# A change to a kernel

A Trainium2 kernel in raw Bass. Each change is traced through the code before it is run; then its result is given, and at the end why.

## The inputs

From the reference program:

~~~python
kernel_name = 'mk_xattn_ffn_d2_seqx_r8_7dc8a7'
~~~

The reference program's inputs, by name, type and shape:

~~~text
x: float32 [4, 256, 256]
itok_BxS_13_99985: int32 [4, 256]
ctx_2048: float32 [4, 256, 256]
itok_BxS_0_1023: int32 [4, 256]
L0_ffn_router_w: float32 [16, 256]
L0_ffn_w_gate: float32 [16, 256, 176]
L0_ffn_w_up: float32 [16, 256, 176]
L0_ffn_w_down: float32 [16, 176, 256]
L0_ffn_sh_gate: float32 [256, 704]
L0_ffn_sh_up: float32 [256, 704]
L0_ffn_sh_down: float32 [704, 256]
L0_ffn_sh_gate_w: float32 [256, 1]
L1_xattn_W_kvc: float32 [256, 64]
L1_xattn_W_dq: float32 [256, 96]
L1_xattn_W_uq: float32 [96, 2048]
L1_xattn_W_qr: float32 [96, 1024]
L1_xattn_W_uk: float32 [64, 2048]
L1_xattn_W_kr: float32 [64, 64]
L1_xattn_W_uv: float32 [64, 2048]
L1_xattn_W_o: float32 [2048, 256]
L1_ffn_w_gate: float32 [1024, 256]
L1_ffn_w_up: float32 [1024, 256]
L1_ffn_w_down: float32 [256, 1024]
~~~

## The kernel

This version passes the check below. Parts that the changes do not touch are left out, as marked.

~~~python
from contextlib import ExitStack
import numpy as np
import concourse.bass as bass
from concourse import mybir
F32 = mybir.dt.float32
F32R = mybir.dt.float32r
BF16 = mybir.dt.bfloat16
I32 = mybir.dt.int32
U32 = mybir.dt.uint32
ALU = mybir.AluOpType
ACT = mybir.ActivationFunctionType
AX_X = mybir.AxisListType.X
P = 128
BANK = 512
B, S, D = 4, 256, 256
N = B * S
NT = N // P
TB = S // P
KD = D // P
HALF = N // 2
NE0 = B
PER_EXPERT = 12500 // NE0
E, TOPK = 16, 4
I_MOE, I_SH = 176, 704
C_SH = -(-I_SH // P)
C_MOE = E * I_MOE // P
NCH = C_SH + C_MOE
GRP = 16
NGRP = C_MOE * P // GRP
H, HD, R, KVC, QC = 16, 128, 64, 64, 96
NPAIR = H // 2
LOOKBACK = 8
NEG = -1e30
SM_SCALE = float(np.float32(1.0) / np.sqrt(np.float32(HD + R)))
FI = 1024
NF = FI // P
QB = 128.0
EPS = 1e-5
ROUND = 12582912.0
K_ID = 0
K_ONE = K_ID + P
K_COS = K_ONE + P
K_SIN = K_COS + 2 * S
# ... lines 44 to 51 stand in the diff
def build(nc, x_d, tok_d, seg_d, ctxT_d, router_d, gu_d, dn_d, kvc_d, dq_d, uq_d, uk_d, uv_d, qr_d, qrs_d,
          kr_d, wo_d, bit_d, const_d, out_d):
    comb_scr = nc.dram_tensor("comb_scratch", (E, I_MOE // GRP, N), F32, kind="Internal").ap()
    ctx = ExitStack()
    with ctx:
        def sb(name, shape, dt=F32, scope=ctx):
            return scope.enter_context(nc.sbuf_tensor(name, shape, dt))
        def sem(name):
            return ctx.enter_context(nc.semaphore(name))
        bank = [ctx.enter_context(nc.psum_tensor(f"bank{i}", [P, BANK], F32)) for i in range(8)]
        X = sb("X", [P, NT, D])
        const = sb("const", [P, K_END])
        ident = const[:, K_ID:K_ID + P]
        ones = const[:, K_ONE:K_ONE + P]
        cos2 = const[:, K_COS:K_COS + 2 * S]
        sin1 = const[:, K_SIN:K_SIN + S]
        keyix = const[:, K_KEY:K_KEY + S]
# ... lines 69 to 75 stand in the diff
        seg = sb("seg", [P, NT], I32)
        segf = sb("segf", [P, 2, NT])
        ge = sb("ge", [P, 3, NT])
        pick = sb("pick", [P, NE0, NT])
        stats = sb("stats", [P, NT, 6])
        mv = sb("mv", [P, 4, NT, 2])
        vare = sb("vare", [P, 4, NT])
        rstd = sb("rstd", [P, 4, NT])
        hn = sb("hn", [P, 2, D])
        dq_hi = sb("dq_hi", [P, KD, QC], F32R)
        dq_lo = sb("dq_lo", [P, KD, QC], F32R)
        rw = sb("rw", [P, KD, E + P])
        rw_hi = sb("rw_hi", [P, KD, E + P], F32R)
        rw_lo = sb("rw_lo", [P, KD, E + P], F32R)
# ... lines 90 to 107 left out
        m.update(place(2048,
                       {"ctxT": ([P, KD, N], F32)},
# ... lines 110 to 127 left out
        wo, bits, ctxT, bias, H_hi, H_lo, xr, K_hi, K_lo, V_hi, V_lo = [m[k] for k in (
            "wo bits ctxT bias H_hi H_lo xr K_hi K_lo V_hi V_lo").split()]
        aq_hi, aq_lo, bq_hi, bq_lo, vo_hi, vo_lo = [m[k] for k in "aq_hi aq_lo bq_hi bq_lo vo_hi vo_lo".split()]
# ... lines 131 to 149 left out
        with last:
# ... lines 151 to 160 left out
            F = sb("F", [P, 2, FI], F32, last)
# ... lines 162 to 171 left out
        with first:
            ctx_hi = sb("ctx_hi", [P, KD, N], F32R, first)
            ctx_lo = sb("ctx_lo", [P, KD, N], F32R, first)
# ... lines 175 to 187 left out
            with one:
# ... lines 189 to 191 left out
                asel = sb("asel", [P, 2, D], F32, one)
# ... lines 193 to 201 left out
        with moe:
# ... lines 203 to 215 left out
            logit = sb("logit", [P, NT, E], F32, moe)
            rmax = sb("rmax", [P, NT], F32, moe)
            prob = sb("prob", [P, NT, E], F32, moe)
            rsum = sb("rsum", [P, NT], F32, moe)
            top8 = sb("top8", [P, NT, 8], F32, moe)
            topix = sb("topix", [P, NT, 8], U32, moe)
            onehot = sb("onehot", [P, NT, TOPK, E], F32, moe)
            comb = sb("comb", [P, NT, E], F32, moe)
            combT = sb("combT", [E, N], F32, moe)
        xin = [sem(f"xin{i}") for i in range(2)]
        ctxin = [sem(f"ctxin{i}") for i in range(KD)]
        wq_in = [sem(f"win{i}") for i in range(4)]
        guin = [sem(f"guin{i}") for i in range(2)]
        dnin = [sem(f"dnin{i}") for i in range(2)]
# ... lines 230 to 238 stand in the diff
         gate_p, up_p, gs_a, gu_v, hid_v, hh_a, hl_v, down_p, x2_v, bsm_v, btot_g, bsc_v, bt_a, bc_v, bits_a,
         sf_v, bias_v) = [sem(n) for n in (
             "lg_v z_p sg_a sg_v rsh_v rex_a cmb_v cbt_p cbt_v cbw gh_a gl_g dh_a dl_g "
             "gate_p up_p gs_a gu_v hid_v hh_a hl_v down_p x2_v bsm_v btot_g bsc_v bt_a bc_v bits_a "
             "sf_v bias_v").split()]
        (ht3_p, ht3_a, ht3_v, qc_p, qc_a, qc_v, ab_p, rot_v, qm_v, qa_g, qh_a, ql_g, s_p, sm_v, nm_v, ex_a, rc_v,
         pn_g, pn_a, pt_p, ph_a, pl_v, o_p, oh_a, ol_v, y_p, x3_v) = [sem(n) for n in (
             "ht3_p ht3_a ht3_v qc_p qc_a qc_v ab_p rot_v qm_v qa_g qh_a ql_g s_p sm_v nm_v ex_a rc_v "
             "pn_g pn_a pt_p ph_a pl_v o_p oh_a ol_v y_p x3_v").split()]
        (had_a, hads_a, xa_v, xi_v, xs_v, xr_v, xt_p, xq_a, dg_v, db_p, db_a, bg_p, bu_p, bt_v, bs_a, bh_v, bhh_a,
         bhl_g, f_p, f1_a, ff_v, fm_v, fsc_v, fr_a, fc_v, ft_p, ft_a, fo_p, x4_v, outd) = [sem(n) for n in (
             "had_a hads_a xa_v xi_v xs_v xr_v xt_p xq_a dg_v db_p db_a bg_p bu_p bt_v bs_a bh_v bhh_a "
             "bhl_g f_p f1_a ff_v fm_v fsc_v fr_a fc_v ft_p ft_a fo_p x4_v outd").split()]
# ... lines 252 to 279 left out
            return 6 if t < TB else t % 2
        def prep_bank(u):
            return 2 + (u % 2 if u < EARLY else u % 4)
        def last_prep(u):
            return max((w for w in range(u) if prep_bank(w) == prep_bank(u)), default=None)
        def split3(eng, out, w_hi, w_lo, m_hi, m_lo, first, last, **kw):
            eng.matmul(out, w_hi, m_hi, start=first, stop=False, **kw)
            eng.matmul(out, w_hi, m_lo, start=False, stop=False, **kw)
            return eng.matmul(out, w_lo, m_hi, start=False, stop=last, **kw)
        @block.sync
# ... lines 290 to 297 stand in the diff
            sp.dma_start(dq[:, :, :], dq_d).then_inc(wq_in[0], 16)
            sp.dma_start(uq[:, :, :], uq_d).then_inc(wq_in[1], 16)
            sp.dma_start(uk[:, :, :], uk_d).then_inc(wq_in[1], 16)
            sp.dma_start(qr[:, :, :], qr_d).then_inc(wq_in[2], 16)
            sp.dma_start(qrs[:, :, :], qrs_d).then_inc(wq_in[2], 16)
            sp.dma_start(uv[:, :, :], uv_d).then_inc(wq_in[3], 16)
            sp.dma_start(wo[:, :, :], wo_d).then_inc(wq_in[3], 16)
            def load_gu(c):
                if c >= 2:
                    sp.wait_ge(gh_a, c - 1)
                    sp.wait_ge(gl_g, c - 1)
                sp.dma_start(gu_raw[:, c % 2, :], gu_d[c]).then_inc(guin[c % 2], 16)
            def load_dn(c):
                if c >= 2:
                    sp.wait_ge(dh_a, c - 1)
                    sp.wait_ge(dl_g, c - 1)
                sp.dma_start(dn_raw[:, c % 2, :], dn_d[c]).then_inc(dnin[c % 2], 16)
            def load_comb(r):
                if r == 0:
                    sp.wait_ge(cbw, 16)
                if r >= 2:
                    sp.wait_ge(hid_v, 2 * (C_SH + r - 1))
                src = comb_scr.rearrange("e g n -> (e g) n")[r * (P // GRP):(r + 1) * (P // GRP), :]
                sp.dma_start(combB[:, r % 2, :], src.unsqueeze(1).to_broadcast([P // GRP, GRP, N])
                             ).then_inc(cbin[r % 2], 16)
            def load_bits(i):
                if i == 0:
                    sp.wait_ge(pfree_v, NPREP)
                else:
                    sp.wait_ge(bt_a, i)
                sp.dma_start(bw[:, :], bit_d[i]).then_inc(bwin[i], 16)
# ... lines 329 to 333 left out
            for c in range(NCH):
# ... lines 335 to 337 left out
                if c == 3:
                    sp.wait_ge(cbt_v, 2)
                    sp.dma_start(comb_scr, combT[:, :].unsqueeze(1).to_broadcast([E, I_MOE // GRP, N])
                                 ).then_inc(cbw, 16)
                    load_comb(0)
                    load_comb(1)
                if c >= C_SH and 2 + c - C_SH < C_MOE:
                    load_comb(2 + c - C_SH)
                if c in (8, 12):
                    load_bits(c // 4 - 1)
            for t in range(NT):
                sp.wait_ge(x4_v, t + 1)
                sp.dma_start(out_d[t * P:(t + 1) * P, :], X[:, t, :]).then_inc(outd, 16)
            sp.wait_ge(outd, 16 * NT)
        @block.gpsimd
# ... lines 353 to 371 stand in the diff
                    lo(kvc_lo[:, :, :], kvc[:, :, :], kvc_hi[:, :, :])
                    lo(kr_lo[:, :, :], kr[:, :, :], kr_hi[:, :, :])
                    lo(dq_lo[:, :, :], dq[:, :, :], dq_hi[:, :, :]).then_inc(wsp_g, 1)
                if t == 2:
                    pool.wait_ge(wsp_a, 2)
                    lo(aq_lo[:, :, R:3 * R], qr[:, :, :], aq_hi[:, :, R:3 * R])
                if t == 3:
                    lo(bq_lo[:, :, :], qrs[:, :, :], bq_hi[:, :, :]).then_inc(wsp_g, 1)
            for z in range(4):
                u = PREP.index(("K", z // 2, z % 2, 1))
                pool.wait_ge(pfree_v, u + 1)
                pool.tensor_tensor(kA[:, z % 2, :], kA[:, z % 2, :], kB[:, z % 2, :], ALU.add).then_inc(kk_g, 1)
# ... lines 384 to 389 left out
                pool.tensor_tensor(dn_lo[:, c % 2, :], dn_raw[:, c % 2, :], dn_hi[:, c % 2, :].bitcast(F32),
                                   ALU.subtract).then_inc(dl_g, 1)
            lo_gu(0)
            for c in range(NCH):
                if c + 1 < NCH:
                    lo_gu(c + 1)
                lo_dn(c)
                if c in (6, 10, 14):
                    i = (c - 6) // 4
                    pool.wait_ge(bsm_v, i + 1)
# ... lines 400 to 406 stand in the diff
            def share01(i):
                r = i % 2
                pool.wait_ge(rc_v, 2 * i + 1)
                if i >= 1:
                    pool.wait_ge(ql_g, i)
                pool.tensor_tensor(pr[:, r, 0:2, :], pr[:, r, 0:2, :],
                                   srec[:, r, 0:2].unsqueeze(2).to_broadcast([P, 2, S]), ALU.mult).then_inc(pn_g, 1)
            def q_add(i):
                r = i % 2
                pool.wait_ge(rot_v, i + 1)
# ... lines 417 to 421 left out
                pool.tensor_tensor(Q[R:P, r, 0:S], Q[R:P, r, 0:S], rot[R:P, r, :], ALU.add).then_inc(qa_g, 1)
                pool.wait_ge(qa_g, 2 * i + 1)
                pool.tensor_tensor(Q[0:R, r, S:2 * S], Q[0:R, r, S:2 * S], rot[0:R, r, :], ALU.add
# ... lines 425 to 428 left out
                pool.tensor_tensor(Q_lo[:, i % 2, :], Q[:, i % 2, :], Q_hi[:, i % 2, :].bitcast(F32), ALU.subtract
                                   ).then_inc(ql_g, 1)
            for i in range(SLOTS):
                if 0 <= i - 1 < PAIRS:
                    q_lo(i - 1)
                if 0 <= i - 3 < PAIRS:
                    share01(i - 3)
                if i < PAIRS:
                    q_add(i)
                if side(i + 1, "turn") is not None:
# ... lines 439 to 445 stand in the diff
                n, c = divmod(v, NF)
                pool.tensor_tensor(hp_lo[n][:, c, :], hp[:, v % 2, :], hp_hi[n][:, c, :].bitcast(F32), ALU.subtract
# ... lines 448 to 456 stand in the diff
                act.wait_ge(ctxin[k], 16)
                copy(ctx_hi[:, k, :], ctxT[:, k, :]).then_inc(cx_a, 1)
            act.wait_ge(rin, 16)
            copy(rw_hi[:, :, :], rw[:, :, :]).then_inc(rw_a, 1)
            def hi1(t):
                act.wait_ge(hT_p, t + 1)
                if t >= 2:
                    act.wait_ge(mm1_p, 2 * (t - 1))
                copy(hT_hi[:, t % 2, :, :], bank[0][:, 0:D].rearrange("p (k q) -> p k q", k=KD)
                     ).then_inc(hT_a, 1)
            def silu1(t):
                act.wait_ge(sel_v, NE0 * (t + 1))
                if t >= 2:
                    act.wait_ge(gpr_v, t - 1)
                act.activation(asil[:, t % 2, :], asel[:, t % 2, :], ACT.Silu).then_inc(sil_a, 1)
            def hi2(t):
                act.wait_ge(gT_p, t + 1)
                if t >= 2:
                    act.wait_ge(mm2_p, 2 * (t - 1))
# ... lines 476 to 491 left out
            def prepare(u):
# ... lines 493 to 506 left out
                if unit[0] == "M":
                    src = b[0:QC, :].rearrange("p (j s c) -> p j s c", s=2, c=KVC)
                    js = slice(4 * unit[1], 4 * unit[1] + 4)
                    copy(aq_hi[:, js, 0:R], src[:, :, 0, :])
                    copy(aq_hi[:, js, 3 * R:4 * R], src[:, :, 1, :]).then_inc(pevac_a, 1)
                if unit[0] == "VO":
                    copy(vo_hi[:, 2 * unit[1]:2 * unit[1] + 2, :], b[:, :].rearrange("p (j d) -> p j d", j=2)
                         ).then_inc(pevac_a, 1)
            for i in range(-1, NT + 5):
                if 0 <= i - 1 < NT:
                    hi2(i - 1)
                if 0 <= i + 1 < NT:
                    hi1(i + 1)
                if 0 <= i < NT:
                    silu1(i)
                if 0 <= i - 4 < NT:
                    hi_h(i - 4, ht2_p, ht2_a, bank[6])
                if i in (3, 4):
# ... lines 525 to 530 stand in the diff
                act.wait_ge(guin[c % 2], 16 * (c // 2 + 1))
                if c >= 2:
                    act.wait_ge(up_p, 2 * (c - 1))
                copy(gu_hi[:, c % 2, :], gu_raw[:, c % 2, :]).then_inc(gh_a, 1)
            def hi_dn(c):
                act.wait_ge(dnin[c % 2], 16 * (c // 2 + 1))
                if c >= 2:
                    act.wait_ge(down_p, 2 * (c - 1))
                copy(dn_hi[:, c % 2, :], dn_raw[:, c % 2, :]).then_inc(dh_a, 1)
            act.wait_ge(pfree_v, NPREP)
            hi_gu(0)
# ... lines 542 to 628 left out
            for i in range(SLOTS):
                if side(i - 1, "turn") is not None:
                    hi_h(side(i - 1, "turn"), ht3_p, ht3_a, bank[1][:, S:2 * S])
                if side(i - 1, "queries") is not None:
# ... lines 633 to 690 left out
        def _(pe):
# ... lines 692 to 707 left out
            def product1(t, b0, w_hi, w_lo, ready, free, done):
                pe.wait_ge(ready, t + 1)
                for z in range(2):
                    if t >= 1:
                        pe.wait_ge(free, NE0 * (t - 1) + 2 * z + 2)
                    cols = slice(z * BANK, (z + 1) * BANK)
                    for k in range(KD):
                        out = bank[b0 + z][:, :]
                        pe.matmul(out, w_hi[:, t % 2, k, :], ctx_hi[:, k, cols], start=(k == 0), stop=False)
                        pe.matmul(out, w_hi[:, t % 2, k, :], ctx_lo[:, k, cols], start=False, stop=False)
                        e = pe.matmul(out, w_lo[:, t % 2, k, :], ctx_hi[:, k, cols], start=False, stop=(k == KD - 1))
                    e.then_inc(done, 1)
            def turn3(t, ready, free, done, bk):
# ... lines 721 to 725 left out
                e.then_inc(done, 1)
            def route(t):
                pe.wait_ge(ht2_v, t + 1)
                for k in range(KD):
                    tile = slice(t * P, (t + 1) * P)
                    e = split3(pe, bank[7][:, t * E:(t + 1) * E], H_hi[:, k, tile], H_lo[:, k, tile],
                               rw_hi[:, k, 0:E], rw_lo[:, k, 0:E], k == 0, k == KD - 1)
                e.then_inc(rt_p, 1)
            def prepare(u):
                unit, b = PREP[u], bank[prep_bank(u)]
                if last_prep(u) is not None:
                    pe.wait_ge(pfree_v, last_prep(u) + 1)
                if unit[0] == "kvT":
                    pe.wait_ge(sel_v, NE0 * NT)
                    pe.wait_ge(wsp_g, 1)
                    cols = slice(unit[1] * HALF, (unit[1] + 1) * HALF)
                    for k in range(KD):
                        e = split3(pe, b[:, :], kvc_hi[:, k, :], kvc_lo[:, k, :], ctx_hi[:, k, cols],
                                   ctx_lo[:, k, cols], k == 0, k == KD - 1)
                elif unit[0] == "K":
                    _, eo, n, ab = unit
                    pe.wait_ge(x1_v, NE0 * NT)
# ... lines 748 to 755 left out
                                         ident[0:KVC, 0:KVC])
                elif unit[0] == "M":
                    pe.wait_ge(wq_in[1], 32)
                    for x in range(8):
                        h = 8 * unit[1] + x
                        e = pe.matmul(b[0:QC, x * KVC:(x + 1) * KVC], uq[:, h, :], uk[:, h, :], start=True, stop=True)
                else:
                    pe.wait_ge(wq_in[3], 32)
                    for x in range(4):
                        h = 4 * unit[1] + x
# ... lines 766 to 772 stand in the diff
                    pe.wait_ge(cx_v, 1)
                    pe.wait_ge(cx_g, 1)
                if 0 <= i < NT:
                    product1(i, 2, hT_hi, hT_lo, hT_v, sel_v, mm1_p)
                if 0 <= i - 1 < NT:
                    turn2(i - 1)
                if 0 <= i + 1 < NT:
                    turn1(i + 1)
                if 0 <= i - 2 < NT:
                    product1(i - 2, 4, gT_hi, gT_lo, gT_v, x1_v, mm2_p)
                if 0 <= i - 4 < NT:
                    turn3(i - 4, hn2_v, ht2_v, ht2_p, bank[6])
                if i - 5 == 0:
                    pe.wait_ge(rw_v, 1)
# ... lines 787 to 792 left out
            def shared_gate(n):
                for k in range(KD):
                    cols = slice(n * HALF, (n + 1) * HALF)
                    e = split3(pe, bank[4 + n][:, :], rw_hi[:, k, E:E + P], rw_lo[:, k, E:E + P], H_hi[:, k, cols],
# ... lines 797 to 821 left out
            def turn_comb(v):
# ... lines 823 to 825 left out
                for t in range(NT):
                    e = turn(bank[2 * (v % 2) + t // 4][0:E, (t % 4) * P:(t % 4 + 1) * P], comb[:, t, :])
# ... lines 828 to 830 left out
            pe.wait_ge(ht2_v, NT)
# ... lines 832 to 855 left out
            def queries(i):
# ... lines 857 to 868 left out
                if side(i - 1, "turn") is not None:
                    pe.wait_ge(ht3_v, side(i - 1, "turn") + 1)
                if side(i - 1, "queries") is not None:
# ... lines 872 to 932 left out
            for i in range(SLOTS):
# ... lines 934 to 945 left out
                if side(i, "turn") is not None:
                    pe.wait_ge(rot_v, i + 1)
                    turn3(side(i, "turn"), hn3_v, ht3_v, ht3_p, bank[1][:, S:2 * S])
                if side(i, "queries") is not None:
# ... lines 950 to 953 left out
            def products(v):
# ... lines 955 to 958 left out
                for g in range(2):
                    if before is not None:
# ... lines 961 to 1018 left out
        def _(dve):
            links = [0]
            def link(ins):
                links[0] += 1
                ins.then_inc(ch_v, 1)
                dve.wait_ge(ch_v, links[0])
            def lo(out, in_, hi):
                return dve.tensor_tensor(out, in_, hi.bitcast(F32), ALU.subtract)
            def copy(out, in_):
                return dve.tensor_copy(out, in_)
            def moments(l, t):
                link(dve.bn_stats(stats[:, t, :], X[:, t, :]))
                link(dve.bn_aggr(mv[:, l, t, :], stats[:, t, :]))
            def normal(out, l, t):
                return dve.tensor_scalar(out, X[:, t, :], mv[:, l, t, 0:1], rstd[:, l, t:t + 1], ALU.subtract,
                                         ALU.mult)
            dve.wait_ge(xin[0], 16)
            moments(0, 0)
            dve.tensor_scalar(vare[:, 0, 0:1], mv[:, 0, 0, 1:2], EPS, None, ALU.add).then_inc(ln_v, 1)
            dve.wait_ge(tin, 32)
            for e_ in range(3):
                link(dve.tensor_scalar(ge[:, e_, :], tok[:, :], float((e_ + 1) * PER_EXPERT), None, ALU.is_ge))
            dve.tensor_scalar(pick[:, 0, :], ge[:, 0, :], -1.0, 1.0, ALU.mult, ALU.add)
            dve.tensor_tensor(pick[:, 1, :], ge[:, 0, :], ge[:, 1, :], ALU.subtract)
            dve.tensor_tensor(pick[:, 2, :], ge[:, 1, :], ge[:, 2, :], ALU.subtract)
# ... lines 1044 to 1055 stand in the diff
            def lo1(t):
# ... lines 1057 to 1076 stand in the diff
                dve.tensor_tensor(gpr[:, t % 2, :], asil[:, t % 2, :], asel[:, t % 2, :], ALU.mult
                                  ).then_inc(gpr_v, 1)
            def lo2(t):
# ... lines 1080 to 1091 stand in the diff
            def lo_h(t, ta, tv, bk):
                dve.wait_ge(ta, t + 1)
                tile = slice(t * P, (t + 1) * P)
                lo(H_lo[:, :, tile], bk[:, 0:D].rearrange("p (k q) -> p k q", k=KD),
                   H_hi[:, :, tile]).then_inc(tv, 1)
            def prepare(u):
                unit, b = PREP[u], bank[prep_bank(u)]
                if unit[0] == "K":
                    _, eo, n, ab = unit
                    dve.wait_ge(pps_p, u + 1)
                    if ab == 0:
# ... lines 1103 to 1110 left out
                    dve.tensor_tensor(dst[:, n, :].rearrange("p (b s) -> p b s", b=2),
                                      b[:, :].rearrange("p (b s) -> p b s", b=2),
                                      table.unsqueeze(1).to_broadcast([P, 2, S]), ALU.mult).then_inc(pfree_v, 1)
                    return
                dve.wait_ge(pevac_a, NCOPIED[u])
                if unit[0] == "kvT":
                    cols = slice(unit[1] * HALF, (unit[1] + 1) * HALF)
                    link(lo(kvT_lo[:, cols], b[0:KVC, :], kvT_hi[:, cols]))
                    dve.engine_nop().then_inc(kvT_v, 1)
                if unit[0] == "M":
                    src = b[0:QC, :].rearrange("p (j s c) -> p j s c", s=2, c=KVC)
                    js = slice(4 * unit[1], 4 * unit[1] + 4)
                    lo(aq_lo[:, js, 0:R], src[:, :, 0, :], aq_hi[:, js, 0:R])
                    link(lo(aq_lo[:, js, 3 * R:4 * R], src[:, :, 1, :], aq_hi[:, js, 3 * R:4 * R]))
                if unit[0] == "VO":
                    js = slice(2 * unit[1], 2 * unit[1] + 2)
                    link(lo(vo_lo[:, js, :], b[:, :].rearrange("p (j d) -> p j d", j=2), vo_hi[:, js, :]))
                dve.engine_nop().then_inc(pfree_v, 1)
            def key_lo(eo, n):
                dve.wait_ge(kh_a, 2 * eo + n + 1)
                dve.wait_ge(kk_g, 2 * eo + n + 1)
# ... lines 1132 to 1156 stand in the diff
                    dve.wait_ge(rw_a, 1)
# ... lines 1158 to 1163 stand in the diff
                prepare(u)
                if PREP[u][0] == "VO" and PREP[u][1] < 2:
                    key_lo(1, PREP[u][1])
            dve.wait_ge(rt_p, NT)
            copy(logit[:, :, :], bank[7][:, 0:NT * E].rearrange("p (t e) -> p t e", t=NT)).then_inc(lg_v, 1)
            dve.wait_ge(lg_v, 1)
            link(dve.tensor_reduce(rmax[:, :], logit[:, :, :], AX_X, ALU.max))
            dve.tensor_tensor(prob[:, :, :], logit[:, :, :], rmax[:, :].unsqueeze(2).to_broadcast([P, NT, E]),
                              ALU.subtract).then_inc(rsh_v, 1)
            def routing():
                dve.wait_ge(rex_a, 1)
                link(dve.tensor_reduce(rsum[:, :], prob[:, :, :], AX_X, ALU.add))
                link(dve.reciprocal(rsum[:, :], rsum[:, :]))
                link(dve.tensor_tensor(prob[:, :, :], prob[:, :, :], rsum[:, :].unsqueeze(2).to_broadcast([P, NT, E]),
                                       ALU.mult))
                for t in range(NT):
                    ins = dve.max(top8[:, t, :], prob[:, t, :])
                link(ins)
                for t in range(NT):
                    ins = dve.max_index(topix[:, t, :], top8[:, t, :], prob[:, t, :])
                link(ins)
                link(dve.tensor_tensor(onehot[:, :, :, :], iota,
                                       topix[:, :, 0:TOPK].unsqueeze(3).to_broadcast([P, NT, TOPK, E]), ALU.is_equal))
                link(dve.tensor_reduce(comb[:, :, :], onehot[:, :, :, :].rearrange("p t k e -> p t e k"), AX_X,
                                       ALU.add))
                link(dve.tensor_tensor(comb[:, :, :], comb[:, :, :], prob[:, :, :], ALU.mult))
                link(dve.tensor_reduce(rsum[:, :], comb[:, :, :], AX_X, ALU.add))
                link(dve.tensor_scalar(rsum[:, :], rsum[:, :], 1e-9, None, ALU.max))
                link(dve.reciprocal(rsum[:, :], rsum[:, :]))
                dve.tensor_tensor(comb[:, :, :], comb[:, :, :], rsum[:, :].unsqueeze(2).to_broadcast([P, NT, E]),
                                  ALU.mult).then_inc(cmb_v, 1)
            def hidden(v):
# ... lines 1196 to 1198 left out
                dve.tensor_tensor(gup[:, v % 2, :], gsil[:, v % 2, :], bank[2 * (v % 2) + 1][:, :], ALU.mult
                                  ).then_inc(gu_v, 1)
                if v < 2:
                    dve.wait_ge(sg_a, v + 1)
                    half = sgB[:, v * HALF:(v + 1) * HALF]
                    dve.tensor_scalar(half, half, 0.5, 0.5, ALU.mult, ALU.add).then_inc(sg_v, 1)
# ... lines 1205 to 1214 left out
                dve.tensor_tensor(hid[:, v % 2, :], gup[:, v % 2, :], weight[:, n * HALF:(n + 1) * HALF], ALU.mult
                                  ).then_inc(hid_v, 1)
            def lo_hid(v):
# ... lines 1218 to 1220 left out
                lo(hid_lo[:, v % 4, :], hid[:, v % 2, :], hid_hi[:, v % 4, :]).then_inc(hl_v, 1)
            def see(t):
                link(dve.tensor_scalar(bias[:, t, :], keyix, segf[:, 0, t:t + 1], NEG, ALU.is_gt, ALU.mult))
                link(dve.tensor_scalar(sbias[:, :], keyix, segf[:, 1, t:t + 1], NEG, ALU.is_lt, ALU.mult))
                dve.tensor_tensor(bias[:, t, :], bias[:, t, :], sbias[:, :], ALU.add).then_inc(bias_v, 1)
                dve.wait_ge(bias_v, t + 1)
            for v in range(UNITS + 1):
                if v == 4:
                    routing()
                if v == VT:
                    for z in range(2):
                        dve.wait_ge(cbt_p, 1)
                        copy(combT[:, z * BANK:(z + 1) * BANK], bank[2 * (v % 2) + z][0:E, :]).then_inc(cbt_v, 1)
# ... lines 1234 to 1237 left out
                if v in (12, 20, 28):
                    i = (v - 12) // 8
                    dve.wait_ge(bwin[i], 16)
                    dve.tensor_reduce(bsum[:, i:i + 1], bw[:, :], AX_X, ALU.add, apply_absolute_value=True
                                      ).then_inc(bsm_v, 1)
                if v in (13, 21, 29):
                    i = (v - 13) // 8
                    dve.wait_ge(btot_g, i + 1)
                    link(dve.tensor_scalar(bscale[:, i:i + 1], btot[:, i:i + 1], 1.0 / (FI * D), EPS, ALU.mult,
# ... lines 1247 to 1249 left out
                    dve.wait_ge(bits_a, (v - 15) // 8 + 1)
                    dve.tensor_scalar(bw[:, :], bw[:, :], ROUND - 1.0, ROUND + 1.0, ALU.max, ALU.min
                                      ).then_inc(bc_v, 1)
                if 34 <= v < 34 + NT:
                    see(v - 34)
            def x2(b_):
                dve.wait_ge(down_p, UNITS - 1 + b_ // 2)
                dve.tensor_tensor(X[:, TB * b_:TB * (b_ + 1), :], X[:, TB * b_:TB * (b_ + 1), :],
                                  bank[4 + b_][:, :].rearrange("p (u d) -> p u d", u=TB), ALU.add).then_inc(x2_v, 1)
            def moments3(t):
                dve.wait_ge(x2_v, t // TB + 1)
# ... lines 1261 to 1267 stand in the diff
            def lo_q(b_, bk):
                dve.wait_ge(qc_a, b_ + 1)
                cols = slice(b_ * S, (b_ + 1) * S)
                lo(q_lo[:, cols], bk[0:QC, :], q_hi[:, cols]).then_inc(qc_v, 1)
            x2(0)
            for t in range(TB):
                moments3(t)
            x2(1)
            for t in range(TB):
                norm3(t)
# ... lines 1278 to 1283 left out
            def rotate(i):
# ... lines 1285 to 1288 left out
                dve.tensor_tensor(rot[:, r, :], bank[1][:, 0:S], sin1, ALU.mult).then_inc(rot_v, 1)
                dve.tensor_tensor(Q[:, r, :], bank[0][:, :], cos2, ALU.mult).then_inc(qm_v, 1)
            def masked(i, h):
# ... lines 1292 to 1295 left out
                for u in range(TB):
                    z = 2 * h + u
                    dve.tensor_tensor_reduce(sc[:, r, z, :], bank[2 + h][:, u * S:(u + 1) * S],
                                             bias[:, TB * b_ + u, :], 1.0, -3.0e38, ALU.add, ALU.max,
                                             smax[:, r, z:z + 1]).then_inc(sm_v, 1)
                if h:
                    dve.wait_ge(sm_v, 4 * (i + 1))
                    dve.tensor_scalar(nmax[:, r, :], smax[:, r, :], -SM_SCALE, None, ALU.mult).then_inc(nm_v, 1)
# ... lines 1304 to 1306 left out
            def lo_p(i):
                for h in range(2):
                    dve.wait_ge(ph_a, 2 * i + h + 1)
                    lo(pT_lo[:, i % 2, h, :], bank[4 + h][:, :], pT_hi[:, i % 2, h, :]).then_inc(pl_v, 1)
            def lo_o(i):
                dve.wait_ge(oh_a, i + 1)
                lo(o_lo[:, i % 2, :], bank[6][:, 0:S], o_hi[:, i % 2, :]).then_inc(ol_v, 1)
            def x3(b_):
                dve.wait_ge(y_p, NPAIR * (b_ + 1))
                for u in range(TB):
                    t = TB * b_ + u
                    dve.tensor_tensor(X[:, t, :], X[:, t, :], bank[7][:, u * D:(u + 1) * D], ALU.add
                                      ).then_inc(x3_v, 1)
            def moments4(t):
                dve.wait_ge(x3_v, t + 1)
# ... lines 1322 to 1328 stand in the diff
                link(dve.reciprocal(xrec[:, t:t + 1], xinv[:, t:t + 1]))
                link(dve.tensor_scalar(xr[:, t, :], hn[:, t % 2, :], xrec[:, t:t + 1], ROUND, ALU.mult, ALU.add))
                dve.tensor_scalar(xr[:, t, :], xr[:, t, :], ROUND - QB, ROUND + QB - 1.0, ALU.max, ALU.min
                                  ).then_inc(xr_v, 1)
            def diagonal(t):
                if t >= 2:
                    dve.wait_ge(xt_p, t - 1)
                dve.tensor_scalar(diag[:, t % 2, :], ident, xinv[:, t:t + 1], None, ALU.mult).then_inc(dg_v, 1)
            for i in range(X3_LAG + NPAIR * (B - 1) + 1):
                if side(i - 1, "turn") is not None:
                    lo_h(side(i - 1, "turn"), ht3_a, ht3_v, bank[1][:, S:2 * S])
                if side(i - 1, "queries") is not None:
                    lo_q(side(i - 1, "queries"), bank[1][:, S:2 * S])
                if side(i, "turn") is not None:
# ... lines 1343 to 1355 left out
                if side(i + 1, "turn") is not None:
# ... lines 1357 to 1367 left out
            def gate_b(v):
# ... lines 1369 to 1373 left out
                dve.tensor_tensor(gt[:, v % 2, :], bank[unit_bank(v, 0)][:, :], invB[:, n * HALF:(n + 1) * HALF],
                                  ALU.mult).then_inc(bt_v, 1)
            def up_b(v):
# ... lines 1377 to 1380 left out
                dve.tensor_tensor(hp[:, v % 2, :], gsl[:, v % 2, :], bank[unit_bank(v, 1)][:, :], ALU.mult
                                  ).then_inc(bh_v, 1)
            def butterfly(t):
# ... lines 1384 to 1387 left out
                for z, op in enumerate((ALU.add, ALU.subtract)):
                    ins = dve.tensor_tensor(F[:, r, z * BANK:(z + 1) * BANK], bank[4][:, :], f1[:, r, :], op)
                    ins.then_inc(ff_v, 1)
            def feature_scale(t):
# ... lines 1392 to 1394 left out
                link(dve.tensor_scalar(fm[:, t:t + 1], fm[:, t:t + 1], fu[:, t:t + 1], EPS, ALU.mult, ALU.max))
                link(dve.tensor_scalar(fi[:, t:t + 1], fm[:, t:t + 1], 1.0 / QB, None, ALU.mult))
                link(dve.reciprocal(fr[:, t:t + 1], fi[:, t:t + 1]))
                dve.tensor_tensor(fs[:, t:t + 1], fr[:, t:t + 1], fu[:, t:t + 1], ALU.mult).then_inc(fsc_v, 1)
# ... lines 1399 to 1402 left out
            def x4(t):
                link(dve.tensor_scalar(fo[:, t:t + 1], fi[:, t:t + 1], bscale[:, 2:3], None, ALU.mult))
                dve.wait_ge(fo_p, t + 1)
                dve.scalar_tensor_tensor(out=X[:, t, :], in0=bank[final_bank(t)][:, 0:D], scalar=fo[:, t:t + 1],
                                         in1=X[:, t, :], op0=ALU.mult, op1=ALU.add).then_inc(x4_v, 1)
# ... lines 1408 to 1414 left out
            link(dve.tensor_scalar(fu[:, :], xinv[:, :], bscale[:, 1:2], float(1.0 / np.sqrt(FI)), ALU.mult,
                                   ALU.mult))
# ... lines 1417 to 1434 left out
def constants():
# ... lines 1436 to 1438 left out
    half = R // 2
    inv = (np.float32(1.0) / np.float32(10000.0) ** (np.arange(half, dtype=np.float32) / np.float32(half)))
    ang = np.arange(S, dtype=np.float32)[:, None] * inv.astype(np.float32)
    cos, sin = np.cos(ang).T.astype(np.float32), np.sin(ang).T.astype(np.float32)
    cos, sin = np.concatenate([cos, cos]), np.concatenate([-sin, sin])
    k[0:R, K_COS:K_COS + S] = 1.0
    k[R:P, K_COS:K_COS + S] = cos
    k[0:R, K_COS + S:K_COS + 2 * S] = cos
    k[R:P, K_COS + S:K_COS + 2 * S] = 1.0
    k[:, K_SIN:K_SIN + S] = np.concatenate([sin, sin])
# ... lines 1449 to 1455 stand in the diff
def kernel(x, itok_BxS_13_99985, ctx_2048, itok_BxS_0_1023, L0_ffn_router_w, L0_ffn_w_gate, L0_ffn_w_up,
           L0_ffn_w_down, L0_ffn_sh_gate, L0_ffn_sh_up, L0_ffn_sh_down, L0_ffn_sh_gate_w, L1_xattn_W_kvc,
           L1_xattn_W_dq, L1_xattn_W_uq, L1_xattn_W_qr, L1_xattn_W_uk, L1_xattn_W_kr, L1_xattn_W_uv, L1_xattn_W_o,
           L1_ffn_w_gate, L1_ffn_w_up, L1_ffn_w_down):
    import concourse.bacc as bacc
    from concourse.bass_utils import run_bass_kernel_spmd
    a = np.asarray
    c = np.ascontiguousarray
    def rows(w):
        w = a(w)
# ... lines 1466 to 1468 left out
    def columns(w, shared):
        w, shared = a(w), a(shared)
        pad = np.zeros((D, C_SH * P - I_SH), shared.dtype)
        flat = np.concatenate([shared, pad, w.transpose(1, 0, 2).reshape(D, E * I_MOE)], axis=1)
# ... lines 1473 to 1475 left out
    dn = np.concatenate([down, np.zeros((C_SH * P - I_SH, D), down.dtype), a(L0_ffn_w_down).reshape(E * I_MOE, D)])
# ... lines 1477 to 1491 left out
    arrays = {
        "x": a(x).reshape(NT, P, D).transpose(1, 0, 2), "tok": by_token(itok_BxS_13_99985),
        "seg": by_token(itok_BxS_0_1023), "ctxT": rows(a(ctx_2048).reshape(N, D).T),
# ... lines 1495 to 1506 left out
~~~

## The check

Each version is built for the chip and then run in the instruction-level simulator with its race detector on. The run must end, and the outputs must be finite and agree with the reference within bounds. A version can fail by a data race, a semaphore race, a deadlock, NaN or inf, wrong values, a read of memory that it has not written, or a refusal by the build. The simulator fills memory that was never written with NaN and refuses most reads of bytes that still belong to an earlier tile. The race detector takes semaphore waits and drains, with what follows from them, as order. Queue order serves between TensorE's matmuls and transposes, except in the row-tile case below; on another engine it does not order a compute instruction's write after an earlier compute instruction's read, whatever the distance. It also counts as data races, when nothing orders them, two engines on one PSUM bank and 32-partition quadrant, reads included; two matmuls from different row tiles of one tiling mode into one bank and quadrant; and two Pool instructions in which different Q7 cores both read or both write the same 16 partitions, the cores being counted from each operand's start partition. A wait on an engine's compute instruction covers its earlier compute instructions. Most reads of SBUF or PSUM bytes last written under another tensor's name are refused, padding included.

## Change 1, to the kernel above

~~~diff
--- before.py
+++ after.py
@@ -44,8 +44,7 @@
 K_KEY = K_SIN + S
 K_HAD = K_KEY + S
 K_IOTA = K_HAD + P
-K_MHALF = K_IOTA + E
-K_RND = K_MHALF + NT
+K_RND = K_IOTA + E
 K_END = K_RND + 2
 def odd(a):
     return bin(a).count("1") % 2 == 1
@@ -69,7 +68,7 @@
         had1 = const[:, K_HAD:K_HAD + P]
         expix = const[:, K_IOTA:K_IOTA + E].unsqueeze(1).to_broadcast([P, TOPK, E])
         iota = expix.unsqueeze(1).to_broadcast([P, NT, TOPK, E])
-        mhalf = const[:, K_MHALF:K_MHALF + NT]
+        mhalf = sb("mhalf", [P, NT])
         rnd = const[:, K_RND:K_RND + 1]
         nrnd = const[:, K_RND + 1:K_RND + 2]
         tok = sb("tok", [P, NT], I32)
@@ -230,9 +229,9 @@
         cbin = [sem(f"cbin{i}") for i in range(2)]
         bwin = [sem(f"bwin{i}") for i in range(3)]
         (cin, tin, ch_v, ln_v, ln_p, hn_v, hT_p, hT_a, hT_v, hn2_v, hn3_v, mm1_p, sel_v, sil_a, gpr_v, gT_p, gT_a, gT_v, mm2_p,
-         x1_v, ht2_p, ht2_a, ht2_v, rt_p, cx_a, cx_v, cx_g, rin, rw_a, rw_v) = [sem(n) for n in (
+         x1_v, ht2_p, ht2_a, ht2_v, rt_p, cx_a, cx_v, cx_g, rin, idin, mh_g, st_v, mn_v, rw_a, rw_v) = [sem(n) for n in (
              "cin tin ch_v ln_v ln_p hn_v hT_p hT_a hT_v hn2_v hn3_v mm1_p sel_v sil_a gpr_v gT_p gT_a gT_v mm2_p "
-             "x1_v ht2_p ht2_a ht2_v rt_p cx_a cx_v cx_g rin rw_a rw_v").split()]
+             "x1_v ht2_p ht2_a ht2_v rt_p cx_a cx_v cx_g rin idin mh_g st_v mn_v rw_a rw_v").split()]
         (pps_p, pfree_v, pw_a, pw_v, pevac_a, kvT_v, kk_g, kh_a, kl_v, vz_v, wsp_a, wsp_g) = [sem(n) for n in (
             "pps_p pfree_v pw_a pw_v pevac_a kvT_v kk_g kh_a kl_v vz_v wsp_a wsp_g").split()]
         (lg_v, z_p, sg_a, sg_v, rsh_v, rex_a, cmb_v, cbt_p, cbt_v, cbw, gh_a, gl_g, dh_a, dl_g,
@@ -290,8 +289,9 @@
         def _(sp):
             for i in range(2):
                 sp.dma_start(X[:, 4 * i:4 * i + 4, :], x_d[:, 4 * i:4 * i + 4, :]).then_inc(xin[i], 16)
-            sp.dma_start(tok[:, :], tok_d).then_inc(tin, 16)
-            sp.dma_start(seg[:, :], seg_d).then_inc(tin, 16)
+                if i == 0:
+                    sp.dma_start(tok[:, :], tok_d).then_inc(tin, 16)
+                    sp.dma_start(seg[:, :], seg_d).then_inc(tin, 16)
             sp.dma_start(rw[:, :, :], router_d).then_inc(rin, 16)
             sp.dma_start(kvc[:, :, :], kvc_d).then_inc(wq_in[0], 16)
             sp.dma_start(kr[:, :, :], kr_d).then_inc(wq_in[0], 16)
@@ -353,19 +353,22 @@
         def _(pool):
             def power(l, t, n):
                 return pool.tensor_tensor(rstd[:, l, t:t + n], vare[:, l, t:t + n], mhalf[:, 0:n], ALU.pow)
+            pool.memset(mhalf[:, :], -0.5).then_inc(mh_g, 1)
             pool.memset(V_hi[:, :, :].bitcast(F32), 0.0)
             pool.memset(V_lo[:, :, :].bitcast(F32), 0.0).then_inc(vz_v, 1)
+            pool.wait_ge(mh_g, 1)
             def lo(out, in_, hi):
                 return pool.tensor_tensor(out, in_, hi.bitcast(F32), ALU.subtract)
-            pool.wait_ge(cin, 16)
             pool.wait_ge(ln_v, 1)
             power(0, 0, 1).then_inc(ln_p, 1)
-            pool.wait_ge(cx_a, KD)
-            lo(ctx_lo[:, 1, :], ctxT[:, 1, :], ctx_hi[:, 1, :]).then_inc(cx_g, 1)
+            pool.wait_ge(cx_a, 1)
+            lo(ctx_lo[:, 0, :], ctxT[:, 0, :], ctx_hi[:, 0, :]).then_inc(cx_g, 1)
             pool.wait_ge(ln_v, 2)
-            power(0, 1, NT - 1).then_inc(ln_p, 1)
+            power(0, 1, NT // 2 - 1).then_inc(ln_p, 1)
+            pool.wait_ge(ln_v, 3)
+            power(0, NT // 2, NT // 2).then_inc(ln_p, 1)
             for t in range(NT):
-                pool.wait_ge(ln_v, 2 + t + 1)
+                pool.wait_ge(ln_v, 3 + t + 1)
                 power(1, t, 1).then_inc(ln_p, 1)
                 if t == 1:
                     pool.wait_ge(wsp_a, 1)
@@ -400,7 +403,7 @@
                     pool.partition_all_reduce(btot[:, i:i + 1], bsum[:, i:i + 1], P, bass.bass_isa.ReduceOp.add
                                               ).then_inc(btot_g, 1)
             def power2(t):
-                pool.wait_ge(ln_v, 2 + NT + t + 1)
+                pool.wait_ge(ln_v, 3 + NT + t + 1)
                 power(2, t, 1).then_inc(ln_p, 1)
             for t in range(TB + 1):
                 power2(t)
@@ -439,7 +442,7 @@
                     power2(side(i + 1, "turn"))
                 if i >= X3_LAG and (i - X3_LAG) % NPAIR in (0, 1):
                     t = TB * ((i - X3_LAG) // NPAIR) + (i - X3_LAG) % NPAIR
-                    pool.wait_ge(ln_v, 2 + 2 * NT + t + 1)
+                    pool.wait_ge(ln_v, 3 + 2 * NT + t + 1)
                     power(3, t, 1).then_inc(ln_p, 1)
             for v in range(2 * NF):
                 pool.wait_ge(bhh_a, v + 1)
@@ -448,9 +451,10 @@
                                    ).then_inc(bhl_g, 1)
         @block.scalar
         def _(act):
+            act.dma_start(const[:, 0:K_COS], const_d[:, 0:K_COS]).then_inc(idin, 16)
             for k in range(KD):
                 act.dma_start(ctxT[:, k, :], ctxT_d[:, k, :]).then_inc(ctxin[k], 16)
-            act.dma_start(const[:, :], const_d).then_inc(cin, 16)
+            act.dma_start(const[:, K_COS:], const_d[:, K_COS:]).then_inc(cin, 16)
             def copy(out, in_):
                 return act.activation(out, in_, ACT.Copy)
             for k in range(KD):
@@ -525,6 +529,7 @@
                     split_weights(i - 3)
                 if 0 <= i - NT - 1 < EARLY:
                     prepare(i - NT - 1)
+            act.wait_ge(cin, 16)
             for u in range(EARLY, NPREP):
                 prepare(u)
             def hi_gu(c):
@@ -766,7 +771,7 @@
                         e = pe.matmul(b[(h % 2) * KVC:(h % 2 + 1) * KVC, (x // 2) * D:(x // 2 + 1) * D], uv[:, h, :],
                                       wo[:, h, :], start=True, stop=True)
                 e.then_inc(pps_p, 1)
-            pe.wait_ge(cin, 16)
+            pe.wait_ge(idin, 16)
             for i in range(-1, NT + 5):
                 if i == 0:
                     pe.wait_ge(cx_a, KD)
@@ -1044,12 +1049,8 @@
             copy(pick[:, 3, :], ge[:, 2, :])
             copy(segf[:, 0, :], seg[:, :])
             link(dve.tensor_scalar(segf[:, 1, :], seg[:, :], float(-LOOKBACK), None, ALU.add))
-            dve.wait_ge(cx_a, 1)
-            lo(ctx_lo[:, 0, :], ctxT[:, 0, :], ctx_hi[:, 0, :]).then_inc(cx_v, 1)
-            dve.wait_ge(ln_p, 1)
             def norm1(t):
-                if t >= 1:
-                    dve.wait_ge(ln_p, 2)
+                dve.wait_ge(ln_p, 1 if t == 0 else 2 if t < NT // 2 else 3)
                 if t >= 2:
                     dve.wait_ge(hT_p, t - 1)
                 normal(h1n[:, t % 2, :], 0, t).then_inc(hn_v, 1)
@@ -1057,20 +1058,22 @@
                 dve.wait_ge(hT_a, t + 1)
                 lo(hT_lo[:, t % 2, :, :], bank[0][:, 0:D].rearrange("p (k q) -> p k q", k=KD),
                    hT_hi[:, t % 2, :, :]).then_inc(hT_v, 1)
-            def select(t, out, b0, made, done, first_in):
-                for e_ in range(NE0):
-                    dve.wait_ge(made, 2 * t + e_ // 2 + 1)
-                    src = bank[b0 + e_ // 2][:, (e_ % 2) * D:(e_ % 2 + 1) * D]
-                    if e_ == 0 and first_in is None:
-                        ins = dve.tensor_scalar(out, src, pick[:, 0, t:t + 1], None, ALU.mult)
-                    else:
-                        ins = dve.scalar_tensor_tensor(out=out, in0=src, scalar=pick[:, e_, t:t + 1], in1=out,
-                                                       op0=ALU.mult, op1=ALU.add)
-                    ins.then_inc(done, 1)
-                    dve.wait_ge(done, NE0 * t + e_ + 1)
-            def sel1(t):
-                select(t, asel[:, t % 2, :], 2, mm1_p, sel_v, None)
+            def select(t, e_, out, b0, made, done, first_in):
+                if e_:
+                    dve.wait_ge(done, NE0 * t + e_)
+                dve.wait_ge(made, 2 * t + e_ // 2 + 1)
+                src = bank[b0 + e_ // 2][:, (e_ % 2) * D:(e_ % 2 + 1) * D]
+                if e_ == 0 and first_in is None:
+                    ins = dve.tensor_scalar(out, src, pick[:, 0, t:t + 1], None, ALU.mult)
+                else:
+                    ins = dve.scalar_tensor_tensor(out=out, in0=src, scalar=pick[:, e_, t:t + 1], in1=out,
+                                                   op0=ALU.mult, op1=ALU.add)
+                ins.then_inc(done, 1)
+            def sel1(t, e_):
+                if 0 <= t < NT:
+                    select(t, e_, asel[:, t % 2, :], 2, mm1_p, sel_v, None)
             def gprod(t):
+                dve.wait_ge(sel_v, NE0 * (t + 1))
                 dve.wait_ge(sil_a, t + 1)
                 if t >= 2:
                     dve.wait_ge(gT_p, t - 1)
@@ -1080,12 +1083,20 @@
                 dve.wait_ge(gT_a, t + 1)
                 lo(gT_lo[:, t % 2, :, :], bank[1][:, 0:D].rearrange("p (k q) -> p k q", k=KD),
                    gT_hi[:, t % 2, :, :]).then_inc(gT_v, 1)
-            def x1(t):
-                select(t, X[:, t, :], 4, mm2_p, x1_v, X)
-                moments(1, t)
+            def x1(t, e_):
+                if 0 <= t < NT:
+                    select(t, e_, X[:, t, :], 4, mm2_p, x1_v, X)
+            def stats2(t):
+                dve.wait_ge(x1_v, NE0 * (t + 1))
+                dve.bn_stats(stats[:, t, :], X[:, t, :]).then_inc(st_v, 1)
+            def mean2(t):
+                dve.wait_ge(st_v, t + 1)
+                dve.bn_aggr(mv[:, 1, t, :], stats[:, t, :]).then_inc(mn_v, 1)
+            def variance2(t):
+                dve.wait_ge(mn_v, t + 1)
                 dve.tensor_scalar(vare[:, 1, t:t + 1], mv[:, 1, t, 1:2], EPS, None, ALU.add).then_inc(ln_v, 1)
             def norm2(t):
-                dve.wait_ge(ln_p, 2 + t + 1)
+                dve.wait_ge(ln_p, 3 + t + 1)
                 if t >= 2:
                     dve.wait_ge(ht2_p, t - 1)
                 normal(hn[:, t % 2, :], 1, t).then_inc(hn2_v, 1)
@@ -1132,25 +1143,42 @@
                 cols = slice(n * HALF, (n + 1) * HALF)
                 lo(K_lo[:, eo, cols], kA[:, n, :], K_hi[:, eo, cols]).then_inc(kl_v, 1)
             norm1(0)
-            for t in range(1, NT):
-                dve.wait_ge(xin[t // 4], 16)
+            for t in range(1, NT // 2):
                 moments(0, t)
-            dve.tensor_scalar(vare[:, 0, 1:NT], mv[:, 0, 1:NT, 1], EPS, None, ALU.add).then_inc(ln_v, 1)
+            dve.tensor_scalar(vare[:, 0, 1:NT // 2], mv[:, 0, 1:NT // 2, 1], EPS, None, ALU.add).then_inc(ln_v, 1)
+            dve.wait_ge(cx_a, 2)
+            lo(ctx_lo[:, 1, :], ctxT[:, 1, :], ctx_hi[:, 1, :]).then_inc(cx_v, 1)
             for i in range(-1, NT + 5):
                 if 0 <= i - 1 < NT:
                     lo2(i - 1)
                 if 0 <= i + 1 < NT:
                     lo1(i + 1)
-                if 0 <= i < NT:
-                    sel1(i)
+                sel1(i, 0)
+                if 0 <= i - 3 < NT:
+                    stats2(i - 3)
+                sel1(i, 1)
+                if 0 <= i - 3 < NT:
+                    mean2(i - 3)
+                sel1(i, 2)
+                if 0 <= i - 3 < NT:
+                    variance2(i - 3)
+                sel1(i, 3)
                 if 0 <= i + 2 < NT:
                     norm1(i + 2)
                 if 0 <= i < NT:
                     gprod(i)
-                if 0 <= i - 2 < NT:
-                    x1(i - 2)
+                if i == -1:
+                    dve.wait_ge(xin[1], 16)
+                    for t in range(NT // 2, NT):
+                        moments(0, t)
+                    dve.tensor_scalar(vare[:, 0, NT // 2:NT], mv[:, 0, NT // 2:NT, 1], EPS, None, ALU.add
+                                      ).then_inc(ln_v, 1)
+                x1(i - 2, 0)
                 if 0 <= i - 3 < NT:
                     norm2(i - 3)
+                x1(i - 2, 1)
+                x1(i - 2, 2)
+                x1(i - 2, 3)
                 if 0 <= i - 4 < NT:
                     lo_h(i - 4, ht2_a, ht2_v, bank[6])
                 if i == 3:
@@ -1158,6 +1186,7 @@
                     lo(rw_lo[:, :, :], rw[:, :, :], rw_hi[:, :, :]).then_inc(rw_v, 1)
                 if 0 <= i - NT - 1 < EARLY:
                     prepare(i - NT - 1)
+            dve.wait_ge(cin, 16)
             for u in range(EARLY, NPREP):
                 if PREP[u][0] == "K" and PREP[u][3] == 0 and PREP[u][1]:
                     key_lo(0, PREP[u][2])
@@ -1261,7 +1290,7 @@
                 moments(2, t)
                 dve.tensor_scalar(vare[:, 2, t:t + 1], mv[:, 2, t, 1:2], EPS, None, ALU.add).then_inc(ln_v, 1)
             def norm3(t):
-                dve.wait_ge(ln_p, 2 + NT + t + 1)
+                dve.wait_ge(ln_p, 3 + NT + t + 1)
                 if t >= 2:
                     dve.wait_ge(ht3_p, t - 1)
                 normal(hn[:, t % 2, :], 2, t).then_inc(hn3_v, 1)
@@ -1322,7 +1351,7 @@
                 moments(3, t)
                 dve.tensor_scalar(vare[:, 3, t:t + 1], mv[:, 3, t, 1:2], EPS, None, ALU.add).then_inc(ln_v, 1)
             def quantise(t):
-                dve.wait_ge(ln_p, 2 + 2 * NT + t + 1)
+                dve.wait_ge(ln_p, 3 + 2 * NT + t + 1)
                 link(normal(hn[:, t % 2, :], 3, t))
                 link(dve.tensor_reduce(ax[:, t:t + 1], hn[:, t % 2, :], AX_X, ALU.max, apply_absolute_value=True))
                 link(dve.tensor_scalar(xinv[:, t:t + 1], ax[:, t:t + 1], EPS, 1.0 / QB, ALU.max, ALU.mult))
@@ -1449,7 +1478,6 @@
     k[:, K_KEY:K_KEY + S] = np.arange(S)
     k[:, K_HAD:K_HAD + P] = [[-1.0 if odd(a & b) else 1.0 for b in range(P)] for a in range(P)]
     k[:, K_IOTA:K_IOTA + E] = np.arange(E)
-    k[:, K_MHALF:K_MHALF + NT] = -0.5
     k[:, K_RND] = ROUND
     k[:, K_RND + 1] = -ROUND
     return k
~~~

### Trace

1. The diff, in order:
 - Constants: `K_MHALF` goes and `K_RND` becomes `K_IOTA + E`.
 - `mhalf` becomes its own [P, 8] F32 tensor.
 - New semaphores `idin, mh_g, st_v, mn_v`.
 - SP: tok/seg loads move between the two X halves.
 - Pool: memset of `mhalf`; `cin` wait gone; ctx_lo half 0 instead of 1; layer-0 power split 1+3+4; `ln_v` bases 2 become 3.
 - ACT: const load split into columns 0:K_COS (`idin`) and the rest (`cin`); a `cin` wait before the late prepares.
 - PE: waits `idin` in place of `cin`.
 - DVE: ctx_lo half 1; norm1 waits; select cut into steps; stats2/mean2/variance2; loop order; a `cin` wait; bases 3.
 - `constants()`: the -0.5 columns go.

2. Layout. K_COS = 256, K_SIN = 768, K_KEY = 1024, K_HAD = 1280, K_IOTA = 1408, K_RND = 1424, K_END = 1426. The row shrinks from 1434 to 1426 words, 32 bytes, and `mhalf` takes 32 bytes, so space is level. `k[:, K_RND]` and `rnd` use the same names. The tuple and the string of semaphores both read `rin idin mh_g st_v mn_v rw_a`, so the names bind correctly.

3. Who writes `mhalf` before `power` reads it? `pool.memset(mhalf[:, :], -0.5).then_inc(mh_g, 1)`, then `pool.wait_ge(mh_g, 1)` ahead of every power. All 128 partitions and 8 columns are written; the largest slice is now 4. The Trainium skill's GPSIMD page says consecutive Pool instructions are no barrier between cores; here a semaphore wait stands between them. The V memsets keep `vz_v`. Closed.

4. Const readers. Could one read columns from 256 up before `cin`? `ident` and `ones` are columns 0:256, under `idin`, which PE awaits before turn1(0). DVE reads cos/sin in "K" prepares and in `rotate`, `iota` in routing, and `keyix` in `see`. `dve.wait_ge(cin, 16)` comes before `for u in range(EARLY, NPREP)`. The early prepares run inside the loop (i = 9..12, at most four units). The PREP list is left out. The "K" branch on PE awaits `x1_v`, the release of banks 4 and 5, while `kvT` awaits only `sel_v`. Early units use `2 + u % 2`, banks 2 and 3 only. That agrees with kvT and M being early, 2+2 units, neither of which reads const on DVE or ACT in the printed lines.

5. `ident` on DVE, in `diagonal`: DVE never awaits `idin` itself. PE awaited it, turn1 raised `hT_p`, and DVE awaits `hT_p` in norm1, so the order is carried. The Hadamard columns are read by ACT, after its `cin` wait. Pool reads no const now in the printed lines. ACT has its own wait. Closed.

6. ctx_lo halves. Pool: `wait_ge(cx_a, 1)`, half 0, `cx_g`. DVE: `wait_ge(cx_a, 2)`, half 1, `cx_v`. ACT raises `cx_a` for k = 0 then 1 after each `ctxin[k]`. PE at i = 0 awaits `cx_a` KD, `cx_v` 1 and `cx_g` 1. Both halves are written once and ordered before product1(0).

7. ln counts. DVE: 1 (tile 0), 2 (tiles 1..3), 3 (tiles 4..7, at i = -1), then variance2(t) gives 4+t. Pool: powers after 1, 2, 3, then `3 + t + 1`. `ln_p` follows: 1, 2, 3, then 4+t. norm1 awaits 1 for t = 0, 2 for t = 1..3, 3 for t = 4..7. norm2 awaits 4+t. Layer 2 uses 3+8+t+1 = 12+t, layer 3 uses 20+t, on both sides. All agree.

8. Is there a cycle at the start? DVE reaches `ln_v` 2 before awaiting `cx_a` 2. Pool awaits `cx_a` 1, then `ln_v` 2. ACT depends only on its DMAs. At i = -1, DVE lo1(0) needs `hT_a` 1, from turn1(0) with hn_v 1, already issued by norm1(0). norm1(1) needs `ln_p` 2, raised once Pool sees `ln_v` 2. Then `xin[1]`, moments 4..7, and `ln_v` 3. No cycle.

9. X readers. The removed `xin[t // 4]` wait: tiles 1..3 lie in half 0, awaited at `xin[0]`; tiles 4..7 follow `dve.wait_ge(xin[1], 16)`. norm1(4) runs at i = 2, after that. tok/seg keep `tin` 32.

10. select at i = 3, t = 3. e_ = 0 awaits `mm1_p` 7 and writes asel slot 1. Could gprod(1) still be reading it? PE's product1(3) follows turn2(1), which needs gprod(1) through `gpr_v`. So `mm1_p` carries the order, and silu1(1) lies before gprod(1). e_ = 1 awaits `sel_v` 13, its predecessor's write, and `mm1_p` 7; e_ = 2 awaits 14 and `mm1_p` 8; e_ = 3 awaits 15. The trailing wait is gone, but gprod now opens with `wait_ge(sel_v, 16)`, and ACT has its own.

11. x1(t) and its moments. x1(i-2) steps 0..3 end at `x1_v` 4(t+1); stats2(t) in the next trip awaits exactly that. mean2 awaits `st_v` t+1, variance2 `mn_v` t+1. The VectorE page of the Trainium skill warns that DRAIN does not make a read after write safe; each link here has its wait. stats[:, t] was last read by the linked bn_aggr of layer 0, and in layer 2 is rewritten after the `mn_v` wait. X[:, t] was last read by norm1(t), whose result PE used long before `mm2_p`.

12. Middle and last trips. norm2(i-3) needs Pool's power after variance2(i-3), earlier in the same trip. Its slot wait `ht2_p` t-1 is met by turn3(i-5) in PE trip i-1, which needs norm2(i-5). Pool at t = 1 and 2 waits on `wsp_a`, raised by ACT at i = 3 and 4. ACT at i = 4 needs turn3(0), hence norm2(0) at DVE i = 3, which needs only `ln_p` 4. Last: x1(7) at i = 9, stats2(7) and norm2(7) at i = 10, lo_h(7) at i = 11, range to 12.

13. PSUM. product1 still awaits `sel_v`/`x1_v` at 4(t-1)+2z+2, meaning both selects of that bank are done. PE trip i issues turn1(i+1) before product1(i-2), and DVE issues x1 after lo1, so neither blocks the other.

14. Forecast. The riskiest new access is the late part of const behind the split load, closed by `dve.wait_ge(cin, 16)` and `act.wait_ge(cin, 16)` as far as the printed lines show. Residual doubt is the unseen PREP order and unseen const readers. A pass is expected.

Verdict before the run: it passes the check (chance of passing: 87 in 100).

### Result

The version passed the check.

## Why change 1 passed

A near version failed with a data race:

~~~text
RaceCondition: Single-core race (core 0)
READ(const) without proper synchronization with prior op WRITE(const) that updates cin to 16, but this READ only waited on cin >= 0. The prior op is SDMA packets on HWDGE queue of Activation (qActDynamicHW) engines 0,1,2,3,4,5,6,7,8,9,10,11,12,13,14,15 (#3 on engine 0).
Prior Instruction I-937 : ACT DMACopy out=[dt.float32@const_set+256:[[1434, 128], [1, 1178]]] in=[dt.float32@consts_dram_set+256:[[1434, 128], [1, 1178]]] queue=qActDynamicHW mode=Copy oob_is_err=True cce_op=AluOpType.bypass single_packet=False ant_dge_precooked=True  update:S[cin]+=16
[cut]
~~~

From that version to this one:

~~~diff
--- before.py
+++ after.py
@@ -45,6 +45,5 @@
 K_HAD = K_KEY + S
 K_IOTA = K_HAD + P
-K_MHALF = K_IOTA + E
-K_RND = K_MHALF + NT
+K_RND = K_IOTA + E
 K_END = K_RND + 2
 def odd(a):
@@ -531,4 +530,5 @@
                 if 0 <= i - NT - 1 < EARLY:
                     prepare(i - NT - 1)
+            act.wait_ge(cin, 16)
             for u in range(EARLY, NPREP):
                 prepare(u)
@@ -1187,4 +1187,5 @@
                 if 0 <= i - NT - 1 < EARLY:
                     prepare(i - NT - 1)
+            dve.wait_ge(cin, 16)
             for u in range(EARLY, NPREP):
                 if PREP[u][0] == "K" and PREP[u][3] == 0 and PREP[u][1]:
@@ -1478,5 +1479,4 @@
     k[:, K_HAD:K_HAD + P] = [[-1.0 if odd(a & b) else 1.0 for b in range(P)] for a in range(P)]
     k[:, K_IOTA:K_IOTA + E] = np.arange(E)
-    k[:, K_MHALF:K_MHALF + NT] = -0.5
     k[:, K_RND] = ROUND
     k[:, K_RND + 1] = -ROUND
~~~

The place most easily broken is the split load of `const`. In the passing version `idin` covers only columns 0:256, `K_COS` being 256. Columns from 256 on (cos, sin, keys, Hadamard, iota, rounding constants) arrive under `cin`. The whole-table waits on Pool and PE are gone, so later readers need an order of their own. `act.wait_ge(cin, 16)` and `dve.wait_ge(cin, 16)`, each before `for u in range(EARLY, NPREP)`, give it.

The near version has the split load but lacks both waits. Its message says that a READ of `const` "only waited on cin >= 0" after the write by I-937, which starts at +256 and spans 1178 words per row, that is 1434 - 256. The reader is cut off; it is likely the DVE "K" prepare that multiplies by `table`, though an ACT read is possible.

The two versions also differ in the eight `K_MHALF` columns, unused once `mhalf` is memset on Pool; that does not bear on the order. The deciding rule comes from the message, and the Trainium skill's DMA page agrees: a DMA's data has landed only at the full semaphore count, so the reader must be ordered after it, directly or through another engine. The simulator pass settles nothing about the chip.

The trace in hindsight. The forecast was right. Step 4 decided it: it asked who reads columns from 256 up before `cin` and closed that with DVE's wait ahead of the late prepares, as step 5 did with ACT's; these are the very lines the near version lacks. One detail of step 4 is false: the `kvT` branch on PE awaits not only `sel_v` but also `wsp_g` 1, which does not bear on the `const` readers. Steps 4, 5 and 12 rest partly on left-out lines: the PREP order, the bodies of `turn1` and the Hadamard reads, and `split_weights`. The pass settles, for the simulator, the open doubt about early units and unseen `const` readers.

To carry over. When one load is split over two semaphores and the old whole-table waits are moved or removed, list every reader of the later part on each engine, and find the wait on the second semaphore that precedes its first read, directly or through another engine.
